# A change to a kernel

A Trainium2 kernel in raw Bass. Each change is traced through the code before it is run; then its result is given, and at the end why.

## The kernel

This version passes the check below. Parts that the changes do not touch are left out, as marked.

~~~python
from contextlib import ExitStack
import concourse.bass as bass
from concourse import mybir
F32 = mybir.dt.float32
BF16 = mybir.dt.bfloat16
I32 = mybir.dt.int32
ALU = mybir.AluOpType
ACT = mybir.ActivationFunctionType
AX = mybir.AxisListType
P = 128
UNROLL = 4
WINDOW = 64
ROWS_PER_PART = 2
GROUP = P * ROWS_PER_PART
CHUNK_GROUPS = 4
CHUNK_PAIRS = CHUNK_GROUPS // 2
SUBTILES = CHUNK_GROUPS * ROWS_PER_PART
SUM_BANKS = (0, 1)
TURN_BANKS = (2, 3, 6, 7)
# ... lines 20 to 29 stand in the diff
        step(t, t % UNROLL, t // UNROLL)
    with eng.Fori(peel_front, peel_front + loop_trips) as i:
        for s in range(UNROLL):
            step(i * UNROLL + s, s, i)
    for t in range((peel_front + loop_trips) * UNROLL, total):
        step(t, t % UNROLL, t // UNROLL)
def build(nc, x, dst, edges, w1, b1, w2, b2, w3, b3, w_fx, b_fx, w_x, b_x, w_slice, b_slice,
          w_q, w_k, w_v, w_out, b_out, temperature, out):
    N, F = x.shape
    E = edges.shape[0]
    KF = F // P
    H = temperature.shape[1]
    D, G = w_slice.shape
    S = H * G
# ... lines 44 to 47 left out
    GROUPS = -(-E // GROUP)
    LAST_EDGES = E - (GROUPS - 1) * GROUP
    LAST_PARTS = LAST_EDGES // ROWS_PER_PART
    CHUNKS = -(-GROUPS // CHUNK_GROUPS)
    CHUNK_EDGES = CHUNK_GROUPS * GROUP
# ... lines 53 to 60 stand in the diff
    CLEAR_A = KF * AGG * 5 // 8
    SCALE = float(D) ** -0.5
    assert F == KF * P and P == 2 * G and D == G and S == 512 and AGG >= N + WINDOW
    assert LAST_EDGES % ROWS_PER_PART == 0 and 2 * EDGE_TRIPS == TILES - 1
    MLP_CHUNKS = (TILES - 1) // 4
    with ExitStack() as ctx:
        def sb(name, shape, dt=F32):
            return ctx.enter_context(nc.sbuf_tensor(name, shape, dt))
        def sem(name):
            return ctx.enter_context(nc.semaphore(name))
        x_sb = sb("x_sb", [P, TILES, F])
        big = sb("big", [P, KF * AGG + KF * NPAD])
        agg = big[:, 0:KF * AGG].rearrange("p (h n) -> p h n", h=KF)
# ... lines 74 to 83 stand in the diff
        h2_t = part(1024, 1024).rearrange("p (m n) -> p m n", m=KF)
        wfx_sb = part(2048, 1024).rearrange("p (k n) -> p k n", k=KF)
        wout_sb = part(3072, 1024).rearrange("p (j n) -> p j n", j=PAIRS)
        bout_bc = part(4096, 256)
        bfx_bc = part(4352, 256).rearrange("p (j c) -> p j c", j=PAIRS)
# ... lines 89 to 112 left out
        hot = side[:, 0:UNROLL * SUBTILES * WINDOW].rearrange("p (b t n) -> p b t n", b=UNROLL, t=SUBTILES)
        win_sb = side[:, 2048:3072].rearrange("p (b n) -> p b n", b=2)
# ... lines 115 to 131 left out
        bsl_bc = fold_mem[:, 132:196]
        temp_bc = fold_mem[:, 196:204]
        inv_temp = fold_mem[:, 204:212]
# ... lines 135 to 144 stand in the diff
        b1_sb = sb("b1_sb", [P, KF])
        b2_sb = sb("b2_sb", [P, KF])
        half = sb("half", [P, UNROLL])
        row_no = sb("row_no", [P, 1])
        row_ok = sb("row_ok", [P, 1])
# ... lines 150 to 157 left out
        mean2 = sb("mean2", [P, TILES])
        rstd2 = sb("rstd2", [P, TILES])
        carrier = sb("carrier", [P, 1])
        mx = sb("mx", [P, UNROLL, H])
# ... lines 162 to 172 stand in the diff
        edge_in = [sem(f"edge_in{s}") for s in range(UNROLL)]
        x_in = sem("x_in")
        x_tail_in = sem("x_tail_in")
        fold_in = sem("fold_in")
        mlp_in = sem("mlp_in")
# ... lines 178 to 181 left out
        dst_clear = sem("dst_clear")
# ... lines 183 to 185 left out
        agg_clear = sem("agg_clear")
        prep_v = sem("prep_v")
        prep_t = sem("prep_t")
        hot_ready = sem("hot_ready")
        win_psum = sem("win_psum")
        win_ready = sem("win_ready")
        sums_ready = sem("sums_ready")
        groups_added = sem("groups_added")
# ... lines 194 to 204 left out
        gen_e_in = sem("gen_e_in")
        gen_d_in = sem("gen_d_in")
        gen_v = sem("gen_v")
        gen_hot = sem("gen_hot")
        gen_sums = sem("gen_sums")
        gen_group = sem("gen_group")
# ... lines 211 to 249 left out
        y_out = [sem(f"y_out{q}") for q in range(2)]
        block = ctx.enter_context(nc.Block())
        def tiles_of(t0, n):
# ... lines 253 to 280 stand in the diff
                    sp.dma_start(ring[:, s, 0:TAIL_GROUPS - 1].rearrange("p g k f -> p g (k f)"),
                                 edges[e0:e1, :].rearrange("(g p k) f -> p g (k f)", p=P,
                                                           k=ROWS_PER_PART)).then_inc(edge_in[s], 16)
                    sp.dma_start(ring[0:LAST_PARTS, s, TAIL_GROUPS - 1].rearrange("p k f -> p (k f)"),
                                 edges[e1:E, :].rearrange("(p k) f -> p (k f)",
                                                          k=ROWS_PER_PART)).then_inc(edge_in[s], 16)
                if isinstance(c, int) and c == 0:
                    rest_of_dst()
                if isinstance(c, int) and c == 3:
                    sp.wait_ge(x_clear, 1)
                    sp.dma_start(x_sb[0:LAST_ROWS, TILES - 1, :], x[(TILES - 1) * P:N, :]).then_inc(x_tail_in, 16)
                if s == 0 and before(c, FULL_CHUNKS - 1):
                    if past(c, UNROLL):
                        sp.wait_ge(x_in, i * 16)
# ... lines 295 to 318 stand in the diff
            sp.dma_start(wx, w_x.rearrange("(k p) n -> p k n", p=P)).then_inc(fold_in, 16)
            sp.dma_start(bx_col, b_x.rearrange("(j p) -> p j", p=P), allow_slow_non_contiguous=True).then_inc(fold_in, 16)
            sp.dma_start(bsl_bc, b_slice.rearrange("(a g) -> a g", a=1).broadcast_to([P, G])).then_inc(fold_in, 16)
            sp.dma_start(temp_bc, temperature.rearrange("a h b c -> a (h b c)").broadcast_to([P, H])
# ... lines 323 to 328 left out
            sp.dma_start(bout_bc, b_out.rearrange("(a n) -> a n", a=1).broadcast_to([P, F])).then_inc(late_in, 16)
# ... lines 330 to 336 left out
            def store(t, s, i):
# ... lines 338 to 341 left out
                elif isinstance(t, int) and t == TILES - 1:
                    sp.wait_ge(y_ready, TILES)
                    sp.dma_start(out[t * P:N, :], o_sb[0:LAST_ROWS, s, :]).then_inc(y_out[0], 16)
            run_steps(sp, store, TILES, 0, MLP_CHUNKS)
            sp.wait_ge(y_out[0], 16 * (MLP_CHUNKS + 1))
            sp.wait_ge(y_out[1], 16 * MLP_CHUNKS)
# ... lines 348 to 354 stand in the diff
                               pattern=[[-1, P]], channel_multiplier=1).then_inc(consts, 1)
            pool.iota(iota_w[:, :], [[1, WINDOW]], base=0, channel_multiplier=0,
                      allow_small_or_imprecise_dtypes=True).then_inc(consts, 1)
# ... lines 358 to 365 left out
            pool.memset(big[:, CLEAR_A:KF * AGG], 0.0).then_inc(agg_clear, 1)
            pool.wait_ge(consts, 7)
            def rstd(mv, dest, n, ready, tiles_ready, step_sem, done, count):
                pool.wait_ge(ready, tiles_ready)
                pool.tensor_tensor(var_e[:, 0:n], mv, eps[:, 0:n], ALU.add).then_inc(step_sem, 1)
# ... lines 371 to 388 left out
            def add_b3(i, n):
                pool.tensor_tensor(tiles_of(i * 4, n), tiles_of(i * 4, n),
                                   b3_bc.unsqueeze(1).broadcast_to([P, n, F]), ALU.add).then_inc(xb3_ready, 1)
# ... lines 392 to 395 left out
            pool.wait_ge(h1x_ready, 2 * (EDGE_TRIPS + 1))
# ... lines 397 to 408 left out
            def soft_step(t, s, i):
                if before(t, TILES):
                    pool.wait_ge(max_ready, t + 1)
                    v = soft[:, s, :].rearrange("p (h g) -> p h g", h=H)
                    pool.tensor_tensor(v, v, mx[:, s, :].unsqueeze(2).broadcast_to([P, H, G]),
                                       ALU.subtract).then_inc(shifted, 1)
# ... lines 415 to 417 left out
                if past(t, 1) and before(t, TILES + 1):
                    pool.wait_ge(sw_ready, t)
                    pool.wait_ge(sw_summed, t)
                    pool.tensor_tensor(sw_sum, sw_sum, soft[:, (s - 1) % UNROLL, :], ALU.add).then_inc(sw_summed, 1)
# ... lines 422 to 428 left out
            def residual(t, s, i):
                if past(t, UNROLL):
                    pool.wait_ge(y_ready, t - UNROLL + 1)
                pool.tensor_tensor(xo[:, s, :], x_sb[:, bass.ds(t, 1), :].rearrange("p a f -> p (a f)"),
                                   bout_bc, ALU.add).then_inc(xo_ready, 1)
            run_steps(pool, residual, TILES, 1, MLP_CHUNKS - 1)
        @block.scalar
        def _(act):
            act.dma_start(w1a_sb[:, :, :], w1[0:F, :].rearrange("(k p) n -> p k n", p=P)).then_inc(mlp_in, 16)
            act.dma_start(b1_sb[:, :], b1.rearrange("(m p) -> p m", p=P), allow_slow_non_contiguous=True).then_inc(mlp_in, 16)
            act.dma_start(b2_sb[:, :], b2.rearrange("(m p) -> p m", p=P), allow_slow_non_contiguous=True).then_inc(mlp_in, 16)
            act.wait_ge(agg_clear, 1)
            act.activation(big[:, 0:CLEAR_A], zero[:, 0:1].broadcast_to([P, CLEAR_A]), ACT.Copy).then_inc(agg_clear, 1)
            act.wait_ge(mlp_in, 16 * 3)
# ... lines 443 to 447 left out
            def copy_ln_t(i, n, bank):
                act.wait_ge(ln_tp, i + 1)
                act.activation(ln_t[:, :, 0:n * P], ps[:, bank, :].rearrange("p (k c) -> p k c", k=KF)[:, :, 0:n * P],
                               ACT.Copy).then_inc(ln_t_ready, 1)
            def copy_h1x(i, n, m, bank):
# ... lines 453 to 461 stand in the diff
                    elif s == 1:
                        copy_ln_t(i - 1, 2, 4)
# ... lines 464 to 470 stand in the diff
            copy_ln_t(EDGE_TRIPS, 1, 7)
            copy_h1x(EDGE_TRIPS, 1, 0, 5)
            copy_h1x(EDGE_TRIPS, 1, 1, 6)
            def relus(i, cols, halves):
                act.wait_ge(h1_sum, i + 1)
                act.activation(h1_t[:, :, 0:cols], h1_t[:, :, 0:cols], ACT.Relu).then_inc(h1_ready, 1)
# ... lines 477 to 482 left out
            def copy_xn_t(t, b):
                act.wait_ge(tp_ready, t + 1)
                act.activation(xn_t[:, b], ps[:, 2 + b, 0:2 * P].rearrange("p (k n) -> p k n", k=KF),
                               ACT.Copy).then_inc(xn_t_ready, 1)
            def soft_step(t, s, i):
                if past(t, 3):
                    act.wait_ge(sw_tp, t - 2)
                    act.activation(sw_t[:, :, bass.ds((t - 3) * P, P)],
                                   ps[:, 6 + (s - 3) % 2, :].rearrange("p (j n) -> p j n", j=PAIRS),
                                   ACT.Copy).then_inc(sw_t_ready, 1)
# ... lines 493 to 503 left out
            act.activation(s_t[:, 1, :], ps[:, 5, :], ACT.Copy).then_inc(att_a, 1)
            act.wait_ge(att_clear, 2)
            act.wait_ge(att_p, 1)
            act.activation(q_t[0:D, :], ps[0:D, 0, :], ACT.Copy, scale=SCALE).then_inc(att_a, 1)
# ... lines 508 to 510 left out
            act.activation(vw, ps[:, 4:6, :].rearrange("p b (j f) -> p (b j) f", f=F), ACT.Copy).then_inc(att_a, 1)
            act.wait_ge(att_t, 6)
            act.activation(a_blk[G:2 * G, :, G:2 * G], ps[G:2 * G, 6, 0:PAIRS * G].rearrange("p (j g) -> p j g", j=PAIRS),
                           ACT.Copy).then_inc(att_a, 1)
            def stage_step(t, s, i):
# ... lines 516 to 519 left out
                act.activation(stage[:, s, :].rearrange("p (j n) -> p j n", j=PAIRS),
                               sw_t[:, :, bass.ds(t * P, P)], ACT.Copy).then_inc(staged, 1)
# ... lines 522 to 524 left out
        def _(dve):
            done = [0]
            def then(ins):
                ins.then_inc(prep_v, 1)
# ... lines 529 to 572 stand in the diff
                dve.bn_stats(bn6[:, a, :], x_sb[:, bass.ds(i * 2 + a, 1), :].rearrange("p a f -> p (a f)")
                             ).then_inc(bn_done, 1)
            def norm_sums(i, n):
                dve.wait_ge(bn_done, i * 2 + n)
# ... lines 577 to 596 stand in the diff
                    if s < 2:
                        norm_stats(i, s)
                    if s == 1:
                        norm_sums(i, 2)
                if isinstance(c, int) and c == FULL_CHUNKS - 2:
                    dve.wait_ge(x_tail_in, 16)
# ... lines 603 to 610 stand in the diff
                for n in range(512 // WINDOW):
                    dve.tensor_scalar(g_iota[:, n * WINDOW:(n + 1) * WINDOW], iota_w[:, :], float(n * WINDOW), None,
# ... lines 613 to 644 stand in the diff
                dve.tensor_tensor(h1_t[:, :, 0:cols], ps[:, 0:2, 0:cols], h1x[:, :, bass.ds(i * 4 * P, cols)],
                                  ALU.add).then_inc(h1_sum, 1)
            def residual(i, n):
                if past(i, 1):
# ... lines 649 to 651 left out
                rows = tiles_of(i * 4, n)
                dve.tensor_tensor(rows, rows, ps[:, 4:6, :].rearrange("p b (t f) -> p (b t) f", f=F)[:, 0:n, :],
                                  ALU.add).then_inc(x2_ready, 1)
# ... lines 655 to 664 left out
                dve.tensor_copy(mean2[:, bass.ds(i * 4, n)], mv4[:, 0:n, 0]).then_inc(mean2_ready, 1)
# ... lines 666 to 672 left out
            dve.wait_ge(h1x_ready, 2 * EDGE_TRIPS)
# ... lines 674 to 698 left out
            dve.wait_ge(h1x_ready, 2 * (EDGE_TRIPS + 1))
# ... lines 700 to 706 left out
            def soft_step(t, s, i):
# ... lines 708 to 713 left out
                if before(t, TILES):
# ... lines 715 to 718 left out
                    dve.tensor_tensor(soft[:, s, :], ps[:, s % 2, :], c_bc, ALU.add).then_inc(biased, 1)
                    dve.wait_ge(biased, t + 1)
                    dve.tensor_reduce(mx[:, s, :], heads(soft[:, s, :]), AX.X, ALU.max).then_inc(max_ready, 1)
                if past(t, 1):
                    r = (s - 1) % UNROLL
                    dve.wait_ge(exp_ready, t)
                    dve.tensor_reduce(sm[:, r, :], heads(soft[:, r, :]), AX.X, ALU.add).then_inc(total_ready, 1)
# ... lines 726 to 731 left out
                    dve.tensor_tensor(heads(soft[:, r, :]), heads(soft[:, r, :]),
                                      rc[:, r, :].unsqueeze(2).broadcast_to([P, H, G]), ALU.mult).then_inc(sw_ready, 1)
# ... lines 734 to 757 left out
            for hh in range(2):
                rows = slice(hh * G, (hh + 1) * G)
# ... lines 760 to 769 left out
            for hh in range(2):
                rows = slice(hh * D, (hh + 1) * D)
# ... lines 772 to 775 left out
            dve.tensor_reduce(att_mx[0:G, :], sp3, AX.X, ALU.max).then_inc(biased, 1)
# ... lines 777 to 793 left out
            def finish(t, s, i):
# ... lines 795 to 798 left out
                dve.tensor_tensor(o_sb[:, s, :], ps[:, s, 0:F], xo[:, s, :], ALU.add).then_inc(y_ready, 1)
            run_steps(dve, finish, TILES, 1, MLP_CHUNKS - 1)
        @block.tensor
        def _(pe):
            mm = nc.tensor.matmul
            tr = nc.tensor.transpose
            pe.wait_ge(consts, 7)
            def keep_busy(times, blocks, bank):
# ... lines 807 to 869 stand in the diff
                    for k in range(KF):
                        last = tr(ps[:, bank, k * 256 + a * P:k * 256 + (a + 1) * P], xn[:, a, k * P:(k + 1) * P],
                                  ident[:, :])
                last.then_inc(ln_tp, 1)
            def first_layer_x(i, n, m, bank=5):
                if m == 0:
                    pe.wait_ge(ln_t_ready, i + 1)
                for k in range(KF):
# ... lines 878 to 903 stand in the diff
                    for k in range(KF):
                        last = mm(ps[:, m, 0:cols], lhsT=w1b_sb[:, k, m * P:(m + 1) * P],
                                  rhs=agg[:, k, bass.ds(i * 4 * P, cols)], start=(k == 0), stop=(k == KF - 1))
# ... lines 907 to 1040 left out
            def project(t, s, i):
# ... lines 1042 to 1044 left out
                for j in range(PAIRS):
                    if isinstance(t, int) and t == 0 and j % 2 == 0:
                        pe.wait_ge(att_v, 18 + j // 2)
                    rows = stage[:, s, j * P:(j + 1) * P] if past(t, UNROLL) else sw_t[:, j, t * P:(t + 1) * P]
# ... lines 1049 to 1066 left out
~~~

## The check

Each version is built for the chip and then run in the instruction-level simulator with its race detector on. The run must end, and the outputs must be finite and agree with the reference within bounds. A version can fail by a data race, a semaphore race, a deadlock, NaN or inf, wrong values, a read of memory that it has not written, or a refusal by the build. The simulator fills memory that was never written with NaN and refuses most reads of bytes that still belong to an earlier tile.

## Change 1, to the kernel above

~~~diff
--- before.py
+++ after.py
@@ -20,10 +20,31 @@
 EPS_LN = 1e-5
 EPS_NORM = 1e-5
 CREDIT = 16
+WHOLE = 40
+PAIRED = 84
 def past(t, n):
     return not isinstance(t, int) or t >= n
 def before(t, n):
     return not isinstance(t, int) or t < n
+def sums_ahead(c, groups):
+    if isinstance(c, int):
+        return 2 * min(c, PAIRED) + CHUNK_GROUPS * max(0, c - PAIRED)
+    return c * 2 if groups == 2 else c * CHUNK_GROUPS - 2 * PAIRED
+def run_chunks(eng, step, peel_front, last_trip, total, apart=False):
+    for t in range(peel_front * UNROLL):
+        step(t, t % UNROLL, t // UNROLL, 1 if apart else 2)
+    loops = [(peel_front, WHOLE // UNROLL, 1), (WHOLE // UNROLL, PAIRED // UNROLL, 2)]
+    for lo, hi, groups in loops if apart else [(peel_front, PAIRED // UNROLL, 2)]:
+        with eng.Fori(lo, hi) as i:
+            for s in range(UNROLL):
+                step(i * UNROLL + s, s, i, groups)
+    for t in range(PAIRED, PAIRED + UNROLL):
+        step(t, t % UNROLL, t // UNROLL, CHUNK_GROUPS)
+    with eng.Fori(PAIRED // UNROLL + 1, last_trip) as i:
+        for s in range(UNROLL):
+            step(i * UNROLL + s, s, i, CHUNK_GROUPS)
+    for t in range(last_trip * UNROLL, total):
+        step(t, t % UNROLL, t // UNROLL, CHUNK_GROUPS)
 def run_steps(eng, step, total, peel_front, loop_trips):
     first = peel_front * UNROLL
     for t in range(first):
@@ -53,8 +74,9 @@
     FULL_CHUNKS = E // CHUNK_EDGES
     TAIL_GROUPS = GROUPS - FULL_CHUNKS * CHUNK_GROUPS
     EDGE_TRIPS = FULL_CHUNKS // UNROLL
-    GTILES = -(-GROUPS // P)
-    FULL_GTILES = GROUPS // P
+    PAIRED_TRIPS = PAIRED // UNROLL
+    FEW = CHUNKS - PAIRED
+    ALL_SUMS = 2 * PAIRED + CHUNK_GROUPS * (FULL_CHUNKS - PAIRED) + TAIL_GROUPS
     WIDE = 488
     WIDES = -(-(N + WINDOW) // WIDE)
     AGG = WIDE * WIDES
@@ -74,10 +96,11 @@
         h1x = big[:, KF * AGG:].rearrange("p (h n) -> p h n", h=KF)
         sw_t = big[:, 0:PAIRS * NPAD].rearrange("p (j n) -> p j n", j=PAIRS)
         tmp = big[:, KF * AGG:]
-        rel_g = tmp[:, 1024:2048].rearrange("p (t e) -> p t e", t=GTILES)
-        dst_i = tmp[:, 5000:6024].bitcast(I32).rearrange("p (t e) -> p t e", t=GTILES)
+        rel_one, rel_two, rel_few = [tmp[:, 1024 * n:1024 * (n + 1)] for n in (1, 2, 3)]
+        dst_one, dst_two, dst_few = [tmp[:, 2872 + 1024 * n:2872 + 1024 * (n + 1)].bitcast(I32) for n in (1, 2, 7)]
         ring_mem = sb("ring_mem", [P, UNROLL * CHUNK_GROUPS * ROWS_PER_PART * F])
         ring = ring_mem[:, :].rearrange("p (s g k f) -> p s g k f", s=UNROLL, g=CHUNK_GROUPS, k=ROWS_PER_PART)
+        ring8 = ring_mem[:, :].rearrange("p (s t f) -> p s t f", s=UNROLL, t=SUBTILES)
         def part(start, size):
             return ring_mem[:, start:start + size]
         h1_t = part(0, 1024).rearrange("p (m n) -> p m n", m=KF)
@@ -135,10 +158,11 @@
         ident = sb("ident", [P, P])
         ones = sb("ones", [P, 1])
         iota_w = sb("iota_w", [P, WINDOW])
-        rel = sb("rel", [P, CHUNKS * CHUNK_GROUPS, ROWS_PER_PART])
+        rel = sb("rel", [P, CHUNKS, SUBTILES])
         base_i = xn[:, 2:4, :].rearrange("p b f -> p (b f)").bitcast(I32)
-        base_col = sb("base_col", [P, GTILES])
-        far_col = sb("far_col", [P, GTILES])
+        base_col = sb("base_col", [P, 7])
+        base_one, base_two, base_few = base_col[0:WHOLE, 0:1], base_col[0:PAIRED - WHOLE, 1:3], base_col[0:FEW, 3:7]
+        far_col = sb("far_col", [P, 1])
         far_one = sb("far_one", [P, 1])
         zero = sb("zero", [P, 1])
         far_i = sb("far_i", [1, 2], I32)
@@ -162,11 +186,11 @@
         sm = sb("sm", [P, UNROLL, H])
         rc = sb("rc", [P, UNROLL, H])
         g_iota = part(2048, 512)
-        g_hot = part(2560, 1024).rearrange("p (k n) -> p k n", k=ROWS_PER_PART)
-        g_dst = part(3600, 2).bitcast(I32)
-        g_abs = part(3604, 2)
-        g_cov = part(3608, 2)
-        g_win = part(3612, 2)
+        g_hot = part(2560, 2048).rearrange("p (k n) -> p k n", k=UNROLL)
+        g_dst = part(4608, SUBTILES).bitcast(I32)
+        g_abs = part(4616, SUBTILES)
+        g_cov = part(4624, SUBTILES)
+        g_win = part(4632, SUBTILES)
         ps = ctx.enter_context(nc.psum_tensor("ps", [P, 8, 512], F32))
         dst_in = sem("dst_in")
         dst0_in = sem("dst0_in")
@@ -253,28 +277,31 @@
             return x_sb[:, bass.ds(t0, n), :]
         @block.sync
         def _(sp):
-            full = FULL_GTILES * P * GROUP
-            tile_edges = P * GROUP
-            sp.dma_start(dst_i[:, 0, :], dst[0:tile_edges].rearrange("(p e) -> p e", e=GROUP)).then_inc(dst0_in, 16)
+            def chunk_rows(c, groups):
+                rows = edges[bass.ds(c * CHUNK_EDGES, CHUNK_EDGES), :]
+                return rows.rearrange("(g p k) f -> p g (k f)", g=groups, p=P) if groups > 1 else rows.rearrange(
+                    "(p k) f -> p (k f)", p=P)
+            def slot(s, groups):
+                to = ring8[:, s].rearrange("p t f -> p (t f)")
+                return to.rearrange("p (g x) -> p g x", g=groups) if groups > 1 else to
+            sp.dma_start(dst_one[0:WHOLE, :], dst[0:WHOLE * CHUNK_EDGES].rearrange("(c e) -> c e", e=CHUNK_EDGES)
+                         ).then_inc(dst0_in, 16)
             def rest_of_dst():
-                sp.dma_start(dst_i[:, 1:FULL_GTILES, :],
-                             dst[tile_edges:full].rearrange("(t p e) -> p t e", p=P, e=GROUP)).then_inc(dst_in, 16)
                 sp.wait_ge(dst_clear, 1)
-                whole = GROUPS - 1 - FULL_GTILES * P
-                sp.dma_start(dst_i[0:whole, FULL_GTILES, :],
-                             dst[full:full + whole * GROUP].rearrange("(p e) -> p e", e=GROUP)).then_inc(dst_in, 16)
+                sp.dma_start(dst_two[0:PAIRED - WHOLE, :], dst[WHOLE * CHUNK_EDGES:PAIRED * CHUNK_EDGES].rearrange(
+                    "(c e) -> c e", e=CHUNK_EDGES)).then_inc(dst_in, 16)
+                sp.dma_start(dst_few[0:FEW - 1, :], dst[PAIRED * CHUNK_EDGES:FULL_CHUNKS * CHUNK_EDGES].rearrange(
+                    "(c e) -> c e", e=CHUNK_EDGES)).then_inc(dst_in, 16)
                 row = dst.rearrange("(a e) -> a e", a=1)
-                sp.dma_start(dst_i[whole:whole + 1, FULL_GTILES, 0:LAST_EDGES],
-                             row[:, E - LAST_EDGES:E]).then_inc(dst_in, 16)
-                sp.dma_start(dst_i[whole:whole + 1, FULL_GTILES, LAST_EDGES:GROUP],
-                             row[:, E - (GROUP - LAST_EDGES):E]).then_inc(dst_in, 16)
-            def chunk(c, s, i):
+                tail = E - FULL_CHUNKS * CHUNK_EDGES
+                sp.dma_start(dst_few[FEW - 1:FEW, 0:tail], row[:, E - tail:E]).then_inc(dst_in, 16)
+                sp.dma_start(dst_few[FEW - 1:FEW, tail:TAIL_GROUPS * GROUP],
+                             row[:, E - (TAIL_GROUPS * GROUP - tail):E]).then_inc(dst_in, 16)
+            def chunk(c, s, i, groups):
                 if past(c, UNROLL):
                     sp.wait_ge(win_psum, c - UNROLL + 1)
                 if before(c, FULL_CHUNKS):
-                    sp.dma_start(ring[:, s].rearrange("p g k f -> p g (k f)"),
-                                 edges[bass.ds(c * CHUNK_EDGES, CHUNK_EDGES), :].rearrange(
-                                     "(g p k) f -> p g (k f)", p=P, k=ROWS_PER_PART)).then_inc(edge_in[s], 16)
+                    sp.dma_start(slot(s, groups), chunk_rows(c, groups)).then_inc(edge_in[s], 16)
                 else:
                     e0 = FULL_CHUNKS * CHUNK_EDGES
                     e1 = (GROUPS - 1) * GROUP
@@ -295,24 +322,44 @@
                     sp.dma_start(tiles_of(i * 2, 2),
                                  x[bass.ds(i * (2 * P), 2 * P), :].rearrange("(t p) f -> p t f", p=P)
                                  ).then_inc(x_in, 16)
-            run_steps(sp, chunk, CHUNKS, 1, EDGE_TRIPS - 1)
+            run_chunks(sp, chunk, 1, EDGE_TRIPS, CHUNKS, apart=True)
             sp.wait_ge(win_psum, (FULL_CHUNKS // UNROLL) * UNROLL)
             sp.dma_start(w2_sb, w2.rearrange("(k p) n -> p k n", p=P)).then_inc(w23_in, 16)
             sp.dma_start(w3_sb, w3.rearrange("(k p) n -> p k n", p=P)).then_inc(w23_in, 16)
             sp.dma_start(w1b_sb, w1[F:2 * F, :].rearrange("(k p) n -> p k n", p=P)).then_inc(w1b_in, 16)
             sp.wait_ge(edges_done, 1)
             far = sp.value_load(far_i[0:1, 0:1], min_val=0, max_val=1)
-            def reload(g, parts):
-                sp.wait_ge(gen_group, g + 1)
-                rows = bass.ds(g * GROUP, parts * ROWS_PER_PART)
-                sp.dma_start(ring[0:parts, 0, 0].rearrange("p k f -> p (k f)"),
-                             edges[rows, :].rearrange("(p k) f -> p (k f)", k=ROWS_PER_PART)).then_inc(gen_e_in, 16)
-                sp.dma_start(g_dst[0:parts, :],
-                             dst[rows].rearrange("(p k) -> p k", k=ROWS_PER_PART)).then_inc(gen_d_in, 16)
+            def reload(c, groups):
+                sp.wait_ge(gen_group, c + 1)
+                sp.dma_start(slot(0, groups), chunk_rows(c, groups)).then_inc(gen_e_in, 16)
+                ids = dst[bass.ds(c * CHUNK_EDGES, CHUNK_EDGES)]
+                if groups > 1:
+                    sp.dma_start(g_dst.rearrange("p (g k) -> p g k", g=groups),
+                                 ids.rearrange("(g p k) -> p g k", g=groups, p=P)).then_inc(gen_d_in, 16)
+                else:
+                    sp.dma_start(g_dst, ids.rearrange("(p k) -> p k", p=P)).then_inc(gen_d_in, 16)
+            def reload_last():
+                e0 = FULL_CHUNKS * CHUNK_EDGES
+                e1 = (GROUPS - 1) * GROUP
+                n = (TAIL_GROUPS - 1) * ROWS_PER_PART
+                sp.wait_ge(gen_group, FULL_CHUNKS + 1)
+                sp.dma_start(ring[:, 0, 0:TAIL_GROUPS - 1].rearrange("p g k f -> p g (k f)"),
+                             edges[e0:e1, :].rearrange("(g p k) f -> p g (k f)", p=P, k=ROWS_PER_PART)
+                             ).then_inc(gen_e_in, 16)
+                sp.dma_start(ring[0:LAST_PARTS, 0, TAIL_GROUPS - 1].rearrange("p k f -> p (k f)"),
+                             edges[e1:E, :].rearrange("(p k) f -> p (k f)", k=ROWS_PER_PART)).then_inc(gen_e_in, 16)
+                sp.dma_start(g_dst[:, 0:n].rearrange("p (g k) -> p g k", k=ROWS_PER_PART),
+                             dst[e0:e1].rearrange("(g p k) -> p g k", p=P, k=ROWS_PER_PART)).then_inc(gen_d_in, 16)
+                sp.dma_start(g_dst[0:LAST_PARTS, n:n + ROWS_PER_PART],
+                             dst[e1:E].rearrange("(p k) -> p k", k=ROWS_PER_PART)).then_inc(gen_d_in, 16)
             with sp.If(far > 0):
-                with sp.Fori(0, GROUPS - 1) as g:
-                    reload(g, P)
-                reload(GROUPS - 1, LAST_PARTS)
+                with sp.Fori(0, WHOLE) as c:
+                    reload(c, 1)
+                with sp.Fori(WHOLE, PAIRED) as c:
+                    reload(c, 2)
+                with sp.Fori(PAIRED, FULL_CHUNKS) as c:
+                    reload(c, CHUNK_GROUPS)
+                reload_last()
             sp.wait_ge(edges_done, 2)
             sp.dma_start(b3_bc, b3.rearrange("(a n) -> a n", a=1).broadcast_to([P, F])).then_inc(b3_in, 16)
             sp.wait_ge(h1x_ready, 2 * (EDGE_TRIPS + 1))
@@ -348,7 +395,7 @@
         @block.gpsimd
         def _(pool):
             pool.memset(zero[:, :], 0.0).then_inc(agg_clear, 1)
-            pool.memset(dst_i[:, FULL_GTILES, :], 0).then_inc(dst_clear, 1)
+            pool.memset(dst_few[0:FEW, TAIL_GROUPS * GROUP:CHUNK_EDGES], 0).then_inc(dst_clear, 1)
             pool.memset(ident[:, :], 0.0).then_inc(consts, 1)
             pool.wait_ge(consts, 1)
             pool.affine_select(out=ident[:, :], in_=ident[:, :], compare_op=ALU.not_equal, fill=1.0, base=0,
@@ -453,9 +500,10 @@
                 act.wait_ge(h1x_psum, i * 2 + (m + 1))
                 act.activation(h1x[:, m, bass.ds(i * 2 * P, n * P)], ps[:, bank, m * 256:m * 256 + n * P],
                                ACT.Identity, bias=b1_sb[:, m:m + 1]).then_inc(h1x_ready, 1)
-            def evacuate(c, s, i):
+            def evacuate(c, s, i, groups):
+                cols = groups // 2 * F
                 act.wait_ge(win_psum, c + 1)
-                act.activation(win_sb[:, s % 2, :], ps[:, SUM_BANKS[s % 2], :], ACT.Copy).then_inc(win_ready, 1)
+                act.activation(win_sb[:, s % 2, 0:cols], ps[:, SUM_BANKS[s % 2], 0:cols], ACT.Copy).then_inc(win_ready, 1)
                 if past(c, UNROLL):
                     if s == 0:
                         norm_rows(i - 1, 2)
@@ -464,7 +512,7 @@
                     elif s == 3:
                         copy_h1x(i - 1, 2, 0, 5)
                         copy_h1x(i - 1, 2, 1, 4)
-            run_steps(act, evacuate, CHUNKS, 1, EDGE_TRIPS - 1)
+            run_chunks(act, evacuate, 1, EDGE_TRIPS, CHUNKS)
             norm_rows(EDGE_TRIPS, 1)
             copy_h1x(EDGE_TRIPS - 1, 2, 0, 5)
             copy_h1x(EDGE_TRIPS - 1, 2, 1, 4)
@@ -529,44 +577,52 @@
                 done[0] += 1
                 return done[0]
             def one_hot(c, b):
-                where = rel[:, bass.ds(c * CHUNK_GROUPS, CHUNK_GROUPS), :].rearrange("p g k -> p (g k)")
+                where = rel[:, bass.ds(c, 1), :].rearrange("p c t -> p (c t)")
                 shape = [P, SUBTILES, WINDOW]
                 dve.tensor_tensor(hot[:, b], iota_w[:, :].unsqueeze(1).broadcast_to(shape),
                                   where.unsqueeze(2).broadcast_to(shape), ALU.is_equal).then_inc(hot_ready, 1)
-            def relative(t0, n):
-                dve.wait_ge(prep_v, then(dve.tensor_reduce(base_col[:, t0:t0 + n], dst_i[:, t0:t0 + n, :], AX.X, ALU.min)))
-                dve.wait_ge(prep_v, then(dve.tensor_scalar(base_col[:, t0:t0 + n], base_col[:, t0:t0 + n], 0.0, float(N),
-                                                           ALU.max, ALU.min)))
-                for t in range(t0, t0 + n):
-                    made = then(dve.tensor_scalar(rel_g[:, t, :], dst_i[:, t, :], base_col[:, t:t + 1], None,
-                                                  ALU.subtract))
+            def relative(rows, base, ids, to):
+                n = base.shape[1]
+                of = ids[0:rows, :].rearrange("c (g e) -> c g e", g=n)
+                dve.wait_ge(prep_v, then(dve.tensor_reduce(base, of, AX.X, ALU.min)))
+                dve.wait_ge(prep_v, then(dve.tensor_scalar(base, base, 0.0, float(N), ALU.max, ALU.min)))
+                for g in range(n):
+                    made = then(dve.tensor_scalar(to[0:rows, :].rearrange("c (g e) -> c g e", g=n)[:, g, :], of[:, g, :],
+                                                  base[:, g:g + 1], None, ALU.subtract))
                 return made
-            def into_table(t0, n):
-                for k in range(ROWS_PER_PART):
-                    for t in range(t0, t0 + n):
-                        cols = min(P, CHUNKS * CHUNK_GROUPS - t * P)
-                        made = then(dve.tensor_copy(rel[:, t * P:t * P + cols, k], ps[:, 6 + k, t * P:t * P + cols]))
-                dve.wait_ge(prep_v, made)
+            def into_table(c0, n, bank):
+                return then(dve.tensor_copy(rel[:, c0:c0 + n, :],
+                                            ps[:, bank, 0:SUBTILES * n].rearrange("p (t c) -> p c t", c=n)))
             dve.wait_ge(dst0_in, 16)
-            relative(0, 1)
+            relative(WHOLE, base_one, dst_one, rel_one)
             dve.wait_ge(prep_t, 1)
-            into_table(0, 1)
+            dve.wait_ge(prep_v, into_table(0, WHOLE, 6))
             for c in range(3):
                 one_hot(c, c)
-            dve.wait_ge(dst_in, 16 * 4)
-            dve.wait_ge(prep_v, relative(1, GTILES - 1))
-            dve.wait_ge(prep_v, then(dve.tensor_reduce(far_col[:, :], rel_g, AX.X, ALU.max)))
-            then(dve.tensor_reduce(far_one[:, :], far_col[:, :], AX.X, ALU.max))
-            dve.wait_ge(prep_t, 2)
-            into_table(1, GTILES - 1)
-            dve.wait_ge(agg_clear, 3)
             dve.wait_ge(consts, 7)
             dve.tensor_scalar(row_ok[:, :], row_no[:, :], float(LAST_ROWS), None, ALU.is_lt).then_inc(groups_added, CREDIT)
-            dve.wait_ge(prep_t, 3)
-            then(dve.tensor_copy(base_i[0:1, :], ps[0:1, 5, :]))
-            dve.wait_ge(prep_v, then(dve.tensor_reduce(far_col[0:1, 0:1], ps[0:1, 4, 0:P], AX.X, ALU.max)))
-            table = then(dve.tensor_scalar(far_i[0:1, 0:1], far_col[0:1, 0:1], float(WINDOW), None, ALU.is_ge))
-            dve.wait_ge(prep_v, table)
+            bases_one = then(dve.tensor_copy(base_i[0:1, 0:2 * WHOLE].rearrange("a (c g) -> a c g", g=2),
+                                             ps[0:1, 7, 0:WHOLE].unsqueeze(2).broadcast_to([1, WHOLE, 2])))
+            dve.wait_ge(dst_in, 16 * 4)
+            relative(PAIRED - WHOLE, base_two, dst_two, rel_two)
+            relative(FEW, base_few, dst_few, rel_few)
+            dve.wait_ge(agg_clear, 3)
+            dve.wait_ge(prep_v, bases_one)
+            def rest_of_table():
+                dve.wait_ge(prep_t, 2)
+                into_table(WHOLE, PAIRED - WHOLE, 4)
+                into_table(PAIRED, FEW, 5)
+                then(dve.tensor_copy(base_i[0:1, 2 * WHOLE:2 * PAIRED].rearrange("a (c g) -> a c g", g=2),
+                                     ps[0:1, 5, 128:128 + 2 * (PAIRED - WHOLE)].rearrange("a (g c) -> a c g", g=2)))
+                made = then(dve.tensor_copy(
+                    base_i[0:1, 2 * PAIRED:2 * PAIRED + CHUNK_GROUPS * FEW].rearrange("a (c g) -> a c g", g=CHUNK_GROUPS),
+                    ps[0:1, 5, 256:256 + CHUNK_GROUPS * FEW].rearrange("a (g c) -> a c g", g=CHUNK_GROUPS)))
+                dve.wait_ge(prep_v, made)
+                then(dve.tensor_reduce(far_one[:, :], rel[:, :, :].rearrange("p c t -> p (c t)"), AX.X, ALU.max))
+            def far_flag():
+                dve.wait_ge(prep_t, 3)
+                dve.wait_ge(prep_v, then(dve.tensor_reduce(far_col[0:1, 0:1], ps[0:1, 5, 0:P], AX.X, ALU.max)))
+                then(dve.tensor_scalar(far_i[0:1, 0:1], far_col[0:1, 0:1], float(WINDOW), None, ALU.is_ge))
             base_regs = [dve.alloc_register(f"base{n}") for n in range(UNROLL * CHUNK_GROUPS)]
             base_of = [None] * len(base_regs)
             def norm_stats(i, a):
@@ -577,20 +633,25 @@
                 dve.tensor_copy(carrier[:, :], bn6[:, 0, 0:1])
                 for a in range(n):
                     dve.bn_aggr(mv1[:, a, :], bn6[:, a, :]).then_inc(mv1_ready, 1)
-            def chunk(c, s, i):
+            def chunk(c, s, i, groups):
+                if isinstance(c, int) and c == UNROLL:
+                    rest_of_table()
                 dve.wait_ge(sums_ready, c + 1)
                 if before(c, CHUNKS - 3):
                     one_hot(c + 3, (s + 3) % UNROLL)
                 if s == 0:
-                    dve.load(base_regs, base_i[0:1, bass.ds(i * (UNROLL * CHUNK_GROUPS), UNROLL * CHUNK_GROUPS)])
-                    for n, r in enumerate(base_regs):
+                    n_regs = min(UNROLL, CHUNKS - c) * groups if isinstance(c, int) else UNROLL * groups
+                    dve.load(base_regs[0:n_regs], base_i[0:1, bass.ds(sums_ahead(c, groups), n_regs)])
+                    for n, r in enumerate(base_regs[0:n_regs]):
                         base_of[n] = dve.snap(r, min_val=0, max_val=N)
-                for g in range(CHUNK_GROUPS if before(c, FULL_CHUNKS) else TAIL_GROUPS):
-                    dve.wait_ge(groups_added, c * CHUNK_GROUPS + (CREDIT + g))
-                    win = agg[:, :, bass.ds(base_of[s * CHUNK_GROUPS + g], WINDOW)]
+                for g in range(groups if before(c, FULL_CHUNKS) else TAIL_GROUPS):
+                    dve.wait_ge(groups_added, sums_ahead(c, groups) + (CREDIT + g))
+                    win = agg[:, :, bass.ds(base_of[s * groups + g], WINDOW)]
                     pair = ps[:, TURN_BANKS[s], (g // 2) * F:(g // 2 + 1) * F].rearrange("p (h n) -> p h n", h=KF)
                     dve.tensor_tensor(win, win, pair[:, :, (g % 2) * WINDOW:(g % 2 + 1) * WINDOW],
                                       ALU.add).then_inc(groups_added, 1)
+                if isinstance(c, int) and c == UNROLL + 1:
+                    far_flag()
                 if before(c, FULL_CHUNKS - 1):
                     if s == 0:
                         dve.wait_ge(x_in, i * 16 + 16)
@@ -603,8 +664,8 @@
                     norm_stats(EDGE_TRIPS, 0)
                     dve.wait_ge(rstd1_ready, EDGE_TRIPS)
                     norm_sums(EDGE_TRIPS, 1)
-            run_steps(dve, chunk, CHUNKS, 0, EDGE_TRIPS - 1)
-            dve.wait_ge(groups_added, CREDIT + GROUPS)
+            run_chunks(dve, chunk, 2, EDGE_TRIPS - 1, CHUNKS)
+            dve.wait_ge(groups_added, CREDIT + ALL_SUMS)
             dve.drain().then_inc(edges_done, 1)
             far = dve.value_load(far_i[0:1, 0:1], min_val=0, max_val=1)
             with dve.If(far > 0):
@@ -613,32 +674,33 @@
                                       ALU.add).then_inc(gen_v, 1)
                 dve.wait_ge(gen_v, 8)
                 dve.drain().then_inc(gen_group, 1)
-                PER_GROUP = 3 + WIDES
-                def far_group(g, parts):
-                    step = g * PER_GROUP + 8
-                    dve.wait_ge(gen_d_in, g * 16 + 16)
-                    dve.tensor_copy(g_abs[0:parts, :], g_dst[0:parts, :]).then_inc(gen_v, 1)
-                    dve.tensor_scalar(g_cov[0:parts, :], rel[0:parts, bass.ds(g, 1), :].rearrange("p g k -> p (g k)"),
+                PER_CHUNK = 3 + 2 * WIDES
+                def far_chunk(c, steps):
+                    ahead = c * PER_CHUNK + 8
+                    dve.wait_ge(gen_d_in, c * 16 + (16 if len(steps[1]) == UNROLL else 32))
+                    dve.tensor_copy(g_abs, g_dst).then_inc(gen_v, 1)
+                    dve.tensor_scalar(g_cov, rel[:, bass.ds(c, 1), :].rearrange("p c t -> p (c t)"),
                                       float(WINDOW), float(4 * AGG), ALU.is_lt, ALU.mult).then_inc(gen_v, 1)
-                    dve.wait_ge(gen_v, step + 2)
-                    dve.tensor_tensor(g_abs[0:parts, :], g_abs[0:parts, :], g_cov[0:parts, :], ALU.add).then_inc(gen_v, 1)
-                    for w in range(WIDES):
-                        dve.wait_ge(gen_v, step + (3 + w))
-                        dve.tensor_scalar(g_win[0:parts, :], g_abs[0:parts, :], float(w * WIDE), None,
-                                          ALU.subtract).then_inc(gen_v, 1)
-                        dve.wait_ge(gen_v, step + (4 + w))
-                        for k in range(ROWS_PER_PART):
-                            dve.tensor_scalar(g_hot[0:parts, k, :], g_iota[0:parts, :], g_win[0:parts, k:k + 1], None,
-                                              ALU.is_equal).then_inc(gen_hot, 1)
-                        dve.wait_ge(gen_sums, g * WIDES + (w + 1))
-                        view = agg[:, :, w * WIDE:(w + 1) * WIDE]
-                        last = dve.tensor_tensor(view, view, ps[:, 0:2, 0:WIDE], ALU.add)
-                        last.then_inc(groups_added, 1)
-                        dve.wait_ge(groups_added, g * WIDES + (CREDIT + GROUPS + w + 1))
+                    dve.wait_ge(gen_v, ahead + 2)
+                    dve.tensor_tensor(g_abs, g_abs, g_cov, ALU.add).then_inc(gen_v, 1)
+                    for half_of, tiles in enumerate(steps):
+                        for w in range(WIDES):
+                            turn = half_of * WIDES + w
+                            dve.wait_ge(gen_v, ahead + (3 + turn))
+                            dve.tensor_scalar(g_win, g_abs, float(w * WIDE), None, ALU.subtract).then_inc(gen_v, 1)
+                            dve.wait_ge(gen_v, ahead + (4 + turn))
+                            for t in tiles:
+                                dve.tensor_scalar(g_hot[:, t % UNROLL, :], g_iota, g_win[:, t:t + 1], None,
+                                                  ALU.is_equal).then_inc(gen_hot, 1)
+                            dve.wait_ge(gen_sums, c * (2 * WIDES) + (turn + 1))
+                            view = agg[:, :, w * WIDE:(w + 1) * WIDE]
+                            last = dve.tensor_tensor(view, view, ps[:, 0:2, 0:WIDE], ALU.add)
+                            last.then_inc(groups_added, 1)
+                            dve.wait_ge(groups_added, c * (2 * WIDES) + (CREDIT + ALL_SUMS + turn + 1))
                     dve.memset(g_cov, 0.0).then_inc(gen_group, 1)
-                with dve.Fori(0, GROUPS - 1) as g:
-                    far_group(g, P)
-                far_group(GROUPS - 1, LAST_PARTS)
+                with dve.Fori(0, FULL_CHUNKS) as c:
+                    far_chunk(c, [range(0, UNROLL), range(UNROLL, SUBTILES)])
+                far_chunk(FULL_CHUNKS, [range(0, UNROLL), range(UNROLL, UNROLL + ROWS_PER_PART)])
             dve.drain().then_inc(edges_done, 1)
             def add_h1(i, cols):
                 dve.wait_ge(l1_psum, i + 1)
@@ -807,63 +869,76 @@
                 for _ in range(times):
                     mm(ps[:, bank, 0:blocks * P].rearrange("p (a n) -> p a n", n=P), lhsT=ident[:, :],
                        rhs=ident[:, :].unsqueeze(1).broadcast_to([P, blocks, P]), start=True, stop=True)
-            def into_columns(t0, n):
-                for k in range(ROWS_PER_PART):
-                    for t in range(t0, t0 + n):
-                        src = rel_g[:, t, :].rearrange("p (e k) -> p k e", k=ROWS_PER_PART)[:, k, :]
-                        last = tr(ps[:, 6 + k, t * P:(t + 1) * P], src, ident[:, :])
-                last.then_inc(prep_t, 1)
+            def into_columns(rows, groups, of, bank):
+                by_tile = of[0:rows, :].rearrange("c (g p k) -> c g k p", g=groups, p=P)
+                for t in range(SUBTILES):
+                    per = SUBTILES // groups
+                    last = tr(ps[:, bank, t * rows:(t + 1) * rows], by_tile[:, t // per, t % per, :],
+                              ident[0:rows, 0:rows])
+                return last
+            def base_row(rows, base, bank, col):
+                for g in range(base.shape[1]):
+                    tr(ps[0:1, bank, col + g * rows:col + (g + 1) * rows], base[:, g:g + 1], ident[0:rows, 0:rows])
             def rest_of_table():
-                pe.wait_ge(prep_v, 10)
-                into_columns(1, GTILES - 1)
-                for t in range(GTILES):
-                    tr(ps[0:1, 5, t * P:(t + 1) * P], base_col[:, t:t + 1], ident[:, :])
-                pe.wait_ge(prep_v, 12)
-                tr(ps[0:1, 4, 0:P], far_one[:, 0:1], ident[:, :]).then_inc(prep_t, 1)
+                pe.wait_ge(prep_v, 15)
+                base_row(PAIRED - WHOLE, base_two, 5, 128)
+                base_row(FEW, base_few, 5, 256)
+                into_columns(PAIRED - WHOLE, 2, rel_two, 4)
+                into_columns(FEW, CHUNK_GROUPS, rel_few, 5).then_inc(prep_t, 1)
+            def far_row():
+                tr(ps[0:1, 5, 0:P], far_one[:, 0:1], ident[:, :]).then_inc(prep_t, 1)
             keep_busy(2, 4, 3)
             pe.wait_ge(prep_v, 3)
-            into_columns(0, 1)
-            def window_sums(c, s, i):
+            base_row(WHOLE, base_one, 7, 0)
+            into_columns(WHOLE, 1, rel_one, 6).then_inc(prep_t, 1)
+            def window_sums(c, s, i, groups):
                 pe.wait_ge(hot_ready, c + 1)
                 pe.wait_ge(edge_in[s], i * 16 + (16 if before(c, FULL_CHUNKS) else 32))
-                groups = CHUNK_GROUPS if before(c, FULL_CHUNKS) else TAIL_GROUPS
-                for pair in range(CHUNK_PAIRS):
-                    for k in range(ROWS_PER_PART):
+                per = SUBTILES // groups
+                present = groups if before(c, FULL_CHUNKS) else TAIL_GROUPS
+                for pair in range(groups // 2):
+                    for k in range(per):
                         for side_of in range(2):
                             g = pair * 2 + side_of
-                            if g >= groups:
+                            if g >= present:
                                 continue
-                            parts = P if before(c, FULL_CHUNKS) or g < groups - 1 else LAST_PARTS
+                            parts = P if before(c, FULL_CHUNKS) or g < present - 1 else LAST_PARTS
+                            t = g * per + k
                             last = mm(ps[side_of * WINDOW:(side_of + 1) * WINDOW, SUM_BANKS[s % 2],
                                          pair * F:(pair + 1) * F],
-                                      lhsT=hot[0:parts, s, g * ROWS_PER_PART + k, :], rhs=ring[0:parts, s, g, k, :],
-                                      start=(k == 0), stop=(k == ROWS_PER_PART - 1))
+                                      lhsT=hot[0:parts, s, t, :], rhs=ring8[0:parts, s, t, :],
+                                      start=(k == 0), stop=(k == per - 1))
                 last.then_inc(win_psum, 1)
-            def turn(c, s):
+            def turn(c, s, groups):
                 pe.wait_ge(win_ready, c + 1)
-                pe.wait_ge(groups_added, c * CHUNK_GROUPS + (CREDIT - (UNROLL - 1) * CHUNK_GROUPS))
-                for pair in range(CHUNK_PAIRS):
+                behind = sums_ahead(c - 3, groups) if past(c, 3) else -2 * (3 - c)
+                pe.wait_ge(groups_added, behind + CREDIT)
+                for pair in range(groups // 2):
                     for h in range(KF):
                         cols = slice(pair * F + h * P, pair * F + (h + 1) * P)
                         last = tr(ps[:, TURN_BANKS[s], cols], win_sb[:, s % 2, cols], ident[:, :])
                 last.then_inc(sums_ready, 1)
-            def chunk(c, s, i):
-                window_sums(c, s, i)
-                if isinstance(c, int) and c == 0:
-                    rest_of_table()
+            def chunk(c, s, i, groups):
+                window_sums(c, s, i, groups)
                 if s % 2 == 0:
                     return
                 if past(c, UNROLL):
                     if isinstance(c, int) and c == UNROLL + 1:
+                        pe.wait_ge(prep_v, 20)
+                        pe.wait_ge(mlp_in, 16 * 3)
+                    if isinstance(c, int) and c == UNROLL + 3:
                         pe.wait_ge(prep_v, 21)
-                        pe.wait_ge(mlp_in, 16 * 3)
                     if s == 1:
                         ln_transposes(i - 1, 2)
                     else:
                         first_layer_x(i - 1, 2, 0)
                         first_layer_x(i - 1, 2, 1, bank=4)
-                turn(c - 1, s - 1)
-                turn(c, s)
+                turn(c - 1, s - 1, groups)
+                turn(c, s, groups)
+                if isinstance(c, int) and c == 3:
+                    rest_of_table()
+                if isinstance(c, int) and c == UNROLL + 1:
+                    far_row()
             def ln_transposes(i, n, bank=4):
                 pe.wait_ge(xn1_ready, i * 2 + n)
                 for a in range(n):
@@ -878,26 +953,30 @@
                     last = mm(ps[:, bank, m * 256:m * 256 + n * P], lhsT=w1a_sb[:, k, m * P:(m + 1) * P],
                               rhs=ln_t[:, k, 0:n * P], start=(k == 0), stop=(k == KF - 1))
                 last.then_inc(h1x_psum, 1)
-            run_steps(pe, chunk, CHUNKS, 1, EDGE_TRIPS - 1)
+            run_chunks(pe, chunk, 2, EDGE_TRIPS, CHUNKS)
             first_layer_x(EDGE_TRIPS - 1, 2, 0)
             first_layer_x(EDGE_TRIPS - 1, 2, 1, bank=4)
-            pe.wait_ge(groups_added, CREDIT + (CHUNKS - 2) * CHUNK_GROUPS)
+            pe.wait_ge(groups_added, CREDIT + sums_ahead(CHUNKS - 2, CHUNK_GROUPS))
             ln_transposes(EDGE_TRIPS, 1, bank=7)
             pe.wait_ge(edges_done, 1)
             far = pe.value_load(far_i[0:1, 0:1], min_val=0, max_val=1)
-            def far_group(g, parts):
-                pe.wait_ge(gen_e_in, g * 16 + 16)
-                for w in range(WIDES):
-                    pe.wait_ge(gen_hot, g * (2 * WIDES) + (2 * w + 2))
-                    for h in range(KF):
-                        for k in range(ROWS_PER_PART):
-                            last = mm(ps[:, h, 0:WIDE], lhsT=ring[0:parts, 0, 0, k, h * P:(h + 1) * P],
-                                      rhs=g_hot[0:parts, k, 0:WIDE], start=(k == 0), stop=(k == ROWS_PER_PART - 1))
-                    last.then_inc(gen_sums, 1)
+            def far_chunk(c, steps):
+                for half_of, tiles in enumerate(steps):
+                    parts = P if len(tiles) == UNROLL else LAST_PARTS
+                    pe.wait_ge(gen_e_in, c * 16 + (16 if len(steps[1]) == UNROLL else 32))
+                    for w in range(WIDES):
+                        made = half_of * WIDES * UNROLL + (w + 1) * len(tiles)
+                        pe.wait_ge(gen_hot, c * (2 * WIDES * UNROLL) + made)
+                        for h in range(KF):
+                            for t in tiles:
+                                last = mm(ps[:, h, 0:WIDE], lhsT=ring8[0:parts, 0, t, h * P:(h + 1) * P],
+                                          rhs=g_hot[0:parts, t % UNROLL, 0:WIDE], start=(t == tiles[0]),
+                                          stop=(t == tiles[-1]))
+                        last.then_inc(gen_sums, 1)
             with pe.If(far > 0):
-                with pe.Fori(0, GROUPS - 1) as g:
-                    far_group(g, P)
-                far_group(GROUPS - 1, LAST_PARTS)
+                with pe.Fori(0, FULL_CHUNKS) as c:
+                    far_chunk(c, [range(0, UNROLL), range(UNROLL, SUBTILES)])
+                far_chunk(FULL_CHUNKS, [range(0, UNROLL), range(UNROLL, UNROLL + ROWS_PER_PART)])
             pe.wait_ge(edges_done, 2)
             def layer1(i, cols):
                 for m in range(KF):
~~~

### Trace

1. Hunks in order:
   - Constants `WHOLE`/`PAIRED`, `sums_ahead`, `run_chunks`; `ALL_SUMS` and `FEW` replace the tile counts.
   - `rel_*`/`dst_*` views in `tmp`, `ring8`, `rel` as [P, CHUNKS, 8], `base_col` split in three, `g_*` moved to part 2560 to 4640.
   - SP: dst loads, chunk loads (`apart=True`), far reloads.
   - Pool: memset of `dst_few`.
   - ACT: `evacuate` copies `cols`.
   - DVE: table preparation (`prep_v`, banks 4 to 7), chunk adds, far path.
   - PE: table transposes, `window_sums`, `turn`, far path.

2. Sizes. The old `rel_g`, 1024 columns of 256 per tile, gives GTILES = 4, so GROUPS is 385 to 512 and CHUNKS 97 to 128. The trailing calls need CHUNKS ≡ 2 mod 4. E is not printed; 98 chunks, the smallest fit, is used as an example: FULL_CHUNKS 97, EDGE_TRIPS 24, FEW 14, TILES 49, NPAD 6272. TAIL_GROUPS is taken as 3.

3. `tmp` views. rel: 1024:2048, 2048:3072, 3072:4096. dst: 3872:4896, 4896:5920, 10040:11064 of 12544. Does `rel_few` (to 4096) destroy `dst_one` (from 3872)? The last reader of `dst_one` is `prep_v` increment 3. DVE waits 4 before starting the other regions. Closed. `h1x` trip 4 reaches column 1024 at chunk 23, and trip 14 reaches 10040 much later; the PE waits on `prep_v` at chunks 5 and 7 put the preparation before both.

4. dst coverage. `dst_in` receives `dst_two`, the body of `dst_few`, and two tail pieces: 4 × 16, matching `dst_in, 16 * 4`. The last row gets 0:tail, tail:768, and zeros in 768:1024 from Pool, and `dst_clear` precedes the DMAs. The memset is on columns 768:1024 of all FEW rows, later overwritten in every row but the last by the body DMA behind that wait. No unwritten byte is read by `relative(FEW, ...)`.

5. `prep_v`, counted. Whole: 1, 2, 3 (PE waits 3). `into_table` 4. `bases_one` 5. Two: 6 to 9. Few: 10 to 15 (PE waits 15). `rest_of_table`: 16 to 19, `far_one` 20 (PE waits 20). `far_flag`: 21, 22 (PE waits 21 before bank 5 is reused). `prep_t` gets 1, 2, 3 from chunks' setup, c = 3, c = 5. All agree.

6. Does this circulate waits? PE at c = 3 waits 15, which DVE issues before its chunk 0. DVE `chunk(4)` starts with `prep_t` 2, set at PE c = 3 after `turn(3)`. PE at c = 5 needs `hot_ready` 6, made in DVE chunk 2, then 20, made at the head of chunk 4. DVE `far_flag` waits `prep_t` 3, issued by `far_row` after `turn(5)`, and DVE chunk 5's own `sums_ready` 6 comes from that same turn. PE c = 7 needs `hot_ready` 8 (chunk 4) and `prep_v` 21 (chunk 5). No cycle.

7. PSUM overlap in bank 5. Few columns take 8 × 14 = 112, under 128; base rows sit at 128:216 and 256:312; `far_row` reuses 0:128 after `prep_v` 20. Bank 4: 8 × 44 = 352. Bank 6: 320. An FEW above 16 would collide, and the hidden E decides that; nothing printed forces it above 14. Transposes do not accumulate across each other, so flag clearing does no harm.

8. Can `turn(3)` overwrite bank 7 while `bases_one` reads it? `groups_added` reaches 16 from `row_ok`, which is issued before `bases_one`, so that wait alone does not protect it. PE however issues `window_sums(3)` first, which waits `hot_ready` 4. That is `one_hot(3)` in DVE chunk 0, behind `dve.wait_ge(prep_v, bases_one)`. The Trainium skill states matmuls start and complete in program order. Closed. Bank 6 closes through the wait on `prep_v` 4.

9. Layout. Whole: edge p·8+k into tile k; `into_columns(…, 1)` uses `per` 8 and the same k. Paired: g·4+k on both sides. Four groups: g·2+k on both. `into_table` turns (t c) into c, t. The SP differs from the others only in using groups 1 for c < 40, while PE sums its eight tiles as two halves of four. Both halves get the same base from `broadcast_to([1, WHOLE, 2])`, and the adds are serialised by `groups_added`. Correct sum.

10. `sums_ahead`: c = 40 gives 80, c = 84 gives 168; loop c = 88 gives 352 − 168 = 184 against 168 + 16 = 184. `turn(84)` waits sums before 81, 162 + 16, so chunk 80, the previous user of its bank, is done. Loop c = 88 uses c − 3 = 85: 172, right. The tail: 168 + 52 + 3 = 223 = `ALL_SUMS`. DVE loads 8 registers through c = 80, 16 at 84, 8 at 96; `base_of[s * groups + g]` stays inside.

11. Evacuation. With two groups only columns 0:256 are written and copied. Chunk 84 and 85 fill all 512 of banks 0 and 1, so the tail chunk's missing group reads older finite data, whose sum no DVE add takes. `window_sums(c)` follows `turn(c-2)`, which waited `win_ready`, so bank and `win_sb` reuse hold. Two sides in one bank use partitions 0:64 and 64:128, separate quadrants, so their `start` clears do not cross, as the Trainium skill's PSUM page states the zero region.

12. Loops: SP and PE and ACT run to trip 24, then 96 and 97; DVE to 23, then 92 to 97. `edge_in[1]` before chunk 97 is 384, plus 32, equal to i·16+32.

13. Far path. `gen_v` per chunk 3 + 26; `gen_hot` 104 per chunk; last chunk 52 + 2(w+1). `gen_d_in` and `gen_e_in` wait 32 over the last pair. g_win is rewritten only after `gen_sums`. Ring slot 0 is part 0:2048, below `g_iota`. `g_hot` and its neighbours now reach part 4640, into slot 2; whether `w2_sb` or `w3_sb`, loaded before this path, lie there is in left-out lines. It matters only if some edge is outside its window.

14. Operands. The transposes use [rows, 128] inputs with `ident[0:rows, 0:rows]`, and each compute view starts at partition 0; DMA alone addresses row FEW − 1. The new views are at element alignment.

15. Forecast. The riskiest new access is the DVE read of bank 7 in `bases_one` against `turn(3)`, closed by `dve.wait_ge(prep_v, bases_one)` through `hot_ready` 4. The counts agree throughout. What remains open is the unseen placement near part 4608 and the hidden E. A pass is expected.

Verdict before the run: it passes the check (chance of passing: 82 in 100).

### Result

The version passed the check. It also gave the right result on a Trainium2 chip.

## Why change 1 passed

A near version failed with a data race:

~~~text
RaceCondition: Single-core race (core 0)
WRITE(big) without proper synchronization with prior op WRITE(big) which is Pool instruction #6, but this WRITE is only synchronized with Pool instructions through #4. The current op is SDMA packets on HWDGE queue of SP (qSPDynamicHW) engines 0,1,2,3,4,5,6,7,8,9,10,11,12 (#3 on engine 0).
Prior Instruction I-431 :  PL Memset out=[dt.int32@big_set+23496:[[25232, 14], [1, 256]]] mode=Const constant=0  update:S[dst_clear]++1
[cut]
~~~

From that version to this one:

~~~diff
--- before.py
+++ after.py
@@ -288,4 +288,5 @@
                          ).then_inc(dst0_in, 16)
             def rest_of_dst():
+                sp.wait_ge(dst_clear, 1)
                 sp.dma_start(dst_two[0:PAIRED - WHOLE, :], dst[WHOLE * CHUNK_EDGES:PAIRED * CHUNK_EDGES].rearrange(
                     "(c e) -> c e", e=CHUNK_EDGES)).then_inc(dst_in, 16)
@@ -294,5 +295,4 @@
                 row = dst.rearrange("(a e) -> a e", a=1)
                 tail = E - FULL_CHUNKS * CHUNK_EDGES
-                sp.wait_ge(dst_clear, 1)
                 sp.dma_start(dst_few[FEW - 1:FEW, 0:tail], row[:, E - tail:E]).then_inc(dst_in, 16)
                 sp.dma_start(dst_few[FEW - 1:FEW, tail:TAIL_GROUPS * GROUP],
~~~

The near version broke at the destination table. Pool's `pool.memset(dst_few[0:FEW, TAIL_GROUPS * GROUP:CHUNK_EDGES], 0)` clears columns of all FEW rows, and the body DMA into `dst_few[0:FEW - 1, :]` writes the same columns in every row but the last. `sp.wait_ge(dst_clear, 1)` at the head of `rest_of_dst` orders the two writes.

The near version waited only before the tail-row DMAs, so the body DMA could run beside the memset. Its message names that memset: 14 rows, 256 columns, offset 23496 in rows of 25232, which is `dst_few` from column 768. The DMA on engines 0 to 12 is the body, the only DMA ahead of the near version's wait that writes those bytes: 13 rows give 13 engines under the Trainium skill's DMA rule, while the 44 rows of `dst_two` would give 11.

The deciding rule comes from the message: two writes to the same bytes of `big` need a synchronisation. In the kernel before change 1 the memset covered only tile FULL_GTILES, and the wait stood before the DMAs into that tile. On a chip, a late memset could put zeros over loaded indices; not run.

The trace in hindsight. The forecast was right. Step 4 decided it: it notes that the memset covers all FEW rows and that the body DMA is "behind that wait", which is the pair of the near version's message. Step 3 has two wrong ranges: 2872 + 1024 is 3896, so `dst_one` is 3896:4920 and `dst_two` is 4920:5944; the overlap with `rel_few` remains and its conclusion stands. Step 14's [rows, 128] inputs describe `into_columns` only; `base_row` and `far_row` transpose one-column inputs. Step 15 ranks the bank 7 read in `bases_one` as the riskiest access; step 8 does close it through `hot_ready` 4, but the near run broke at the access of step 4. Step 2 guessed FEW 14 and TAIL_GROUPS 3, since E is not printed; the message's 14 rows and 256 columns confirm both, and so settle step 7's doubt about FEW above 16. Step 13's doubt about `w2_sb` and `w3_sb` rests on left-out lines; the pass does not show whether the far path ran.

To carry over. When a change reshapes a buffer so that a padding memset spans more rows, list every DMA that now writes those bytes and check that the wait on the memset's semaphore precedes the first of them, not only the tail pieces.
